# A change to a kernel

A Trainium2 kernel in raw Bass. Each change is traced through the code before it is run; then its result is given, and at the end why.

## The inputs

From the reference program:

~~~python
kernel_name = 'mk_vit_tower_cls_d1_tok_img256_r4_f965d7'
~~~

The reference program's inputs, by name, type and shape:

~~~text
x: float32 [32, 64, 64, 3]
cls_tok: float32 [1, 1, 64]
L0_tok_fc0_w: float32 [3, 32]
L0_tok_fc0_b: float32 [32]
L0_tok_sw0: float32 [32, 32, 20, 20]
L0_tok_cw0: float32 [32, 32]
L0_tok_cb0: float32 [32]
L0_tok_sw1: float32 [32, 32, 20, 20]
L0_tok_cw1: float32 [32, 32]
L0_tok_cb1: float32 [32]
L0_tok_sw2: float32 [32, 32, 20, 20]
L0_tok_cw2: float32 [32, 32]
L0_tok_cb2: float32 [32]
L0_tok_sw3: float32 [32, 32, 20, 20]
L0_tok_cw3: float32 [32, 32]
L0_tok_cb3: float32 [32]
L0_tok_fc1_w: float32 [32, 64]
L0_tok_fc1_b: float32 [64]
L0_tok_fc2_w: float32 [64, 1]
L0_tok_fc2_b: float32 [1]
L0_attn_w_qkv: float32 [64, 192]
L0_attn_b_qkv: float32 [192]
L0_attn_w_proj: float32 [64, 64]
L0_attn_b_proj: float32 [64]
L0_ffn_gate_w: float32 [64, 64]
L0_ffn_lattice_weights: float32 [64, 64, 64]
L0_ffn_out_w: float32 [64, 64]
L0_ffn_out_b: float32 [64]
L0_ffn_ln_g: float32 [64]
L0_ffn_ln_b: float32 [64]
~~~

## The kernel

This version passes the check below. Parts that the changes do not touch are left out, as marked.

~~~python
from contextlib import ExitStack
import concourse.bass as bass
from concourse import mybir
NIMG, GRID, CH, MODES, LAYERS = 32, 64, 32, 20, 4
FC = 64
RI = 2
B4 = 4
NG = 4
GIMG = B4 * NG
PASSES = NIMG // GIMG
PIX = GRID * GRID
BANK = 512
KYG = MODES // B4
KXD = MODES // B4
MIXB = KYG * KXD
KOUT = RI * MODES
Q = 32
OCT = 8
NOCT = GIMG // OCT
ROUNDS = GIMG // 2
SPW = KYG * KOUT
N_MIX = (MIXB + 3) // 4
SETS = 2
# ... lines 24 to 29 stand in the diff
DH0 = CH + 1
EH0 = DH0 + KOUT
TABLE = EH0 + 4 * Q
ROWN = 64
TOK = GRID + 1
HEADS, HD = 8, 8
EXPERTS, TOPK = 64, 6
RADIUS = 32
EH = EXPERTS // 2
EPS = 1e-5
NT = NIMG * TOK
BC = 4
NC = NIMG // BC
CT = BC * TOK
NZ = 5
ZT = NT // NZ
VH = HD + 1
LW = EXPERTS + 2
SENTINEL = -3.0e38
LB = 8
LK = NIMG // LB
PAIRS = EXPERTS // 2
OUTPUT_AT = [84, 104, 136]
PROJECT_AT = [n + 2 * i for n in OUTPUT_AT for i in range(LB // BC)]
ADD_AT = [n + 2 for n in PROJECT_AT]
CENTRE_AT = [n + 6 for n in OUTPUT_AT]
FINISH_AT = [n + 12 for n in OUTPUT_AT]
ZR = 6
LN_STEP = 13
ROWS_AT, CHOICE_AT, PARTS_AT = 26, 32, 40
TAIL_STEPS = 52
CHOICE_PAIRS = [None] + [[first + s * span // 12 for s in range(13)] for first, span in ((0, 12), (13, 14), (28, 12))]
def rows_step(i):
    if i <= ROWS_AT + 5 * BC:
        return (i - ROWS_AT) // BC if i >= ROWS_AT and (i - ROWS_AT) % BC == 0 else None
    return 6 + (i - ROWS_AT - 22) // 2 if i in (ROWS_AT + 22, ROWS_AT + 24) else None
SELECTED = EXPERTS // 16
LAG = 3
TAIL_LOADS = 13
CONST_LOADS = 8
F32, BF16 = mybir.dt.float32, mybir.dt.bfloat16
ALU = mybir.AluOpType
ACT = mybir.ActivationFunctionType
AX = mybir.AxisListType
class Count:
    def __init__(self, sem, per_turn, unit=1, credit=0):
        self.sem, self.stride, self.unit, self.credit = sem, per_turn * unit, unit, credit
class Steps:
    def __init__(self, eng):
        self.eng, self.turn = eng, 0
    def wait(self, count, done):
        value = self.turn * count.stride + done * count.unit + count.credit
        if value > 0:
            self.eng.wait_ge(count.sem, value)
    def next(self):
        self.turn += 1
def vit_kernel(nc, coords_w, coords_c, expand0, fc0_t, tables, spec_w, fc1_w, fc1_b, fc2_w, fc2_b,
               w_qkv, b_qk, b_v, w_proj, b_proj, gate_w, w_expert, out_w, out_b, ln_g, ln_b, cls_rows,
               head_mask, outside, band4, dft_w, idft_w, ident_in,
               spec_scr, hid_scr, out):
    ctx = ExitStack()
    with ctx:
        def sb(name, shape, dt=F32):
            return ctx.enter_context(nc.sbuf_tensor(name, shape, dt))
        def sem(name):
            return ctx.enter_context(nc.semaphore(name))
        X = sb("X", [128, NG, B4, 4, 4, GRID])
        XC = sb("XC", [128, GIMG, 2, GRID])
        WORK = sb("WORK", [128, 2 * 5120])
        SPEC = sb("SPEC", [128, KYG, MODES, RI * GIMG])
        SW = sb("SW", [128, RING, B4, MODES * CH])
        MIXED = sb("MIXED", [128, MIXB * 128])
# ... lines 102 to 108 stand in the diff
        G = work[:, 0:8192].rearrange("p (s b h o v) -> p s b h o v", s=2, b=B4, o=CH, v=2)
        MODE = [m.rearrange("p (y k o) -> p y k o", y=2, o=2 * CH)
                for m in (work[:, 8192:8192 + 2 * MODES * CH], spec_mem[:, 0:2 * MODES * CH])]
        FH = work[:, 4096:8192].rearrange("p (r n) -> p r n", n=BANK)
        HO = work[:, 8192:10240].rearrange("p (a b) -> p a b", a=4)
        DW = sb("DW", [128, 2, 2 * Q])
        EW = sb("EW", [128, 3 * GRID])
        ident = sb("ident", [128, 128])
        TABLES = sb("TABLES", [128, LAYERS, TABLE])
        E0 = sb("E0", [128, OCT, 128])
        F0 = sb("F0", [CH, OCT, Q])
        W0 = sb("W0", [128, OCT, CH])
        W1 = sb("W1", [128, FC])
        B1 = sb("B1", [128, 1])
        W2 = sb("W2", [128, CH])
        B2 = sb("B2", [128, 1])
        WQKVZ, WP = sb("WQKV", [128, 3 * GRID]), sb("WP", [GRID, GRID])
        WQKV = WQKVZ[0:GRID]
        BQK, BV, BP = sb("BQK", [GRID, 2]), sb("BV", [TOK, GRID]), sb("BP", [TOK, GRID])
        GATE, WO, OB = sb("GATE", [GRID, EXPERTS]), sb("WO", [128, GRID]), sb("OB", [TOK, GRID])
        LNG, LNB = sb("LNG", [TOK, GRID]), sb("LNB", [TOK, GRID])
        HM = sb("HM", [GRID, HEADS])
        OUTSIDE = sb("OUTSIDE", [TOK, TOK])
        BAND4 = sb("BAND4", [TOK, 4 * TOK])
        T1 = work[:, 0:5120].rearrange("p (s a b) -> p s a b", s=2, a=KOUT)
# ... lines 134 to 144 stand in the diff
        piece_used = Count(sem("weights_piece_used"), KYG, credit=KYG - 1)
        piece_in = [Count(sem(f"weights_piece_loaded{i}"), SLOT.count(i), unit=64) for i in range(RING)]
        stored = [Count(sem(f"modes_stored{g}"), 1, unit=16) for g in range(NG)]
        straight_in = Count(sem("first_modes_copied"), 1, unit=16 * 2 * KXD)
        loaded = [None] + [Count(sem(f"modes_loaded{g}"), 1, unit=32) for g in range(1, NG)]
        ih_full, g_ready = Count(sem("inverse_rows_full"), 2 * NG), Count(sem("inverse_rows_ready"), 4 * NG, credit=4)
        x_full, x_ready = Count(sem("x_full"), 4 * NG, credit=16), Count(sem("x_ready"), 4 * NG, credit=16)
        c0_full, z0_ready = Count(sem("coords_columns_full"), 1), Count(sem("coords_rows_on_partitions"), NOCT)
        s0_full, s0_ready = Count(sem("coords_spectrum_full"), 1), Count(sem("coords_spectrum_ready"), 1)
        w0_full, w0_ready = Count(sem("fc0_pointwise_full"), 1), Count(sem("fc0_pointwise_ready"), 1)
        xw_in, xc_in = Count(sem("coords_pixels_loaded"), 1, unit=16), Count(sem("coords_loaded"), 1, unit=16)
        fc1_full, fc1_ready = Count(sem("fc1_full"), NF), Count(sem("fc1_ready"), NF)
        fc2_full, fc2_ready = Count(sem("fc2_full"), GIMG), Count(sem("fc2_ready"), GIMG)
        ho_out = Count(sem("hidden_stored"), NG, unit=128)
        arena = X[:].rearrange("p g b q c w -> p (g b q c w)")
        H = arena[0:TOK, 0:2048].rearrange("p (b d) -> p b d", b=NIMG)
        Y = arena[0:TOK, 2048:6144].rearrange("p (b t d) -> p b t d", b=NIMG, t=2)
        TMP = arena[0:TOK, 6144:8192].rearrange("p (b d) -> p b d", b=NIMG)
        YT = arena[:, 8192:8192 + NT]
        QTW = arena[:, 10272:10272 + NT + 128]
        QT = QTW[0:GRID, 0:NT]
        KT = arena[0:GRID, 12352:12352 + NT]
        V = T1[0:TOK, 0].rearrange("p a b -> p (a b)")[:, 0:NIMG * HEADS * VH].rearrange("p (b h e) -> p b h e", b=NIMG, h=HEADS)
        VZ = T1[:, 0].rearrange("p a b -> p (a b)")
        O = T1[0:TOK, 1].rearrange("p a b -> p (a b)")[:, 0:2048].rearrange("p (b d) -> p b d", b=NIMG)
        modes_mem = TR.rearrange("p r a b c -> p (r a b c)")
        sw_mem = SW[:].rearrange("p a b c -> p (a b c)")
        KMZ = sw_mem[:, 8320:8320 + 2 * HEADS * CT].rearrange("p (r h t) -> p r h t", r=2, h=HEADS)
        KM = KMZ[0:GRID]
        HT = HEADS * TOK
        PR = sw_mem[0:TOK, 0:4 * HT].rearrange("p (r h t) -> p r h t", r=4, h=HEADS)
        PTZ = sw_mem[:, 4 * HT:6 * HT].rearrange("p (r h t) -> p r h t", r=2, h=HEADS)
        PT = PTZ[0:TOK]
        NV = TMP
        OT = MIXED[0:GRID, 0:2 * CT].rearrange("p (r t) -> p r t", r=2)
        LG = arena[0:TOK, 14272:14272 + NIMG * LW].rearrange("p (b e) -> p b e", b=NIMG)
        LR = MIXED[0:TOK, 640:640 + NIMG * LW].rearrange("p (b e) -> p b e", b=NIMG)
# ... lines 182 to 231 left out
        SPR = [PSALL[:, 2 * i:2 * i + 2, 0:4 * TOK] for i in range(2)]
        PTP = PSALL[:, 4:6, 0:4 * TOK]
        def straight(eng, d, x):
            at = 64 * x + RI * B4 * d
            eng.dma_start(MODE[0][at:at + RI * B4].rearrange("p y k o -> p y (k o)"),
                          MIXED[NG * x:128:2 * NG, d * MODES * CH:(d + 1) * MODES * CH]
                          ).then_inc(straight_in.sem, 16)
# ... lines 239 to 249 left out
        def tail_tensor(pe):
            pe.wait_ge(tail_w, 16 * TAIL_LOADS)
            pe.wait_ge(wide_zeroed, 1)
            def transposes(c, src, width, dst, full):
                for i in range(BC):
                    m = pe.transpose(dst[0:width, i * TOK:(i + 1) * TOK], src(c * BC + i), ident[0:TOK, 0:TOK])
# ... lines 256 to 278 left out
            for i in range(6):
                pe.matmul(PS[7], ident[:], TABLES[:, :, 0:128], start=True, stop=True)
# ... lines 281 to 310 left out
            def turn_probs(b):
# ... lines 312 to 314 left out
                for h in range(HEADS):
                    m = pe.transpose(PTP[0:TOK, h // 4, h % 4 * TOK:(h % 4 + 1) * TOK], PR[:, b % 4, h, :],
                                     ident[0:TOK, 0:TOK])
# ... lines 318 to 338 left out
            def gate_rows(c):
                if c == 0:
                    pe.wait_ge(pj_ready, (ROWS_AT - 5) // BC)
                elif c == 1:
                    pe.wait_ge(pj_ready, (ROWS_AT - 5) // BC + 1)
                elif c == 2:
# ... lines 345 to 357 left out
            def score_rows(c):
# ... lines 359 to 364 left out
                for i in range(BC):
                    b = c * BC + i
                    for g in range(2):
                        m = pe.transpose(PS[6 + g][0:3 * EH, i * TOK:(i + 1) * TOK],
                                         SC3[b // LB % 2][:, b % LB, g].rearrange("p t e -> p (t e)"), ident[0:TOK, 0:TOK])
# ... lines 370 to 404 left out
            def expert_products(n):
# ... lines 406 to 409 left out
                for i in range(2):
                    m = pe.matmul(PS[4 + z % 2][64 * i:64 * i + GRID, 0:ZT], WE[:, ep + i, :], ZX[:, (n + i) % ZR, :],
                                  start=(ep == 0), stop=(ep == PAIRS - 2), tile_position=(0, 64 * i), skip_group_check=True)
# ... lines 413 to 438 left out
        def tail_scalar(act):
            act.wait_ge(tail_w, 16 * TAIL_LOADS)
            def feature_rows(c, rows, done):
                act.wait_ge(yt_full, done + c + 1)
                nc.scalar.copy(YT[0:rows, c * CT:(c + 1) * CT], PS[c % 2][0:rows, 0:CT]).then_inc(yt_ready, 1)
# ... lines 444 to 485 left out
            def high_part(c):
                t = slice(c * CT, (c + 1) * CT)
                act.wait_ge(st_full, c + 1)
                nc.scalar.copy(PARTS3[0:3 * EH, :, t], PSALL[0:3 * EH, 6:8, 0:CT]).then_inc(high_ready, 1)
# ... lines 490 to 555 left out
        def tail_pool(pool):
# ... lines 557 to 561 left out
            pool.wait_ge(mix_full.sem, PASSES * LAYERS * mix_full.stride)
# ... lines 563 to 593 left out
            for i in range(TAIL_STEPS):
# ... lines 595 to 599 left out
                if i < 3 * SELECTED:
                    r, e = EH * (i // SELECTED), i % SELECTED * 8
                    pool.wait_ge(sub_ready, i + 1)
                    nc.gpsimd.tensor_copy(SEL[r:r + EH].rearrange("p a n -> p (a n)").rearrange("p (e n) -> p e n", e=EH)[:, e:e + 8],
                                          ident[r:r + EH, r + e:r + e + 8].unsqueeze(2).broadcast_to([EH, 8, GRID])
# ... lines 605 to 655 left out
        def tail_vector(dve):
# ... lines 657 to 663 left out
            def rows(x, n):
                return x.unsqueeze(1).broadcast_to([TOK, n, GRID])
# ... lines 666 to 683 left out
            def in_head(m):
                if m in (9, 10):
                    if m == 9:
                        dve.wait_ge(fc1_full.sem, fc1_full.stride + GIMG)
# ... lines 688 to 694 left out
            def tail():
# ... lines 696 to 700 left out
                for c in range(NC):
# ... lines 702 to 709 left out
                    nc.vector.tensor_tensor(V[:, c * BC:(c + 1) * BC, :, 0:HD],
                                            heads(PS[4][0:TOK, 0:BC * GRID].rearrange("p (b d) -> p b d", b=BC)),
                                            heads(rows(BV[:], BC)), ALU.add).then_inc(v_ready, 1)
# ... lines 713 to 754 left out
                def rest(c):
                    t = slice(c * CT, (c + 1) * CT)
                    dve.wait_ge(high_ready, c + 1)
                    nc.vector.tensor_tensor(REST[0:2 * EH, :, t], PSALL[0:2 * EH, 6:8, 0:CT], PARTS3[0:2 * EH, :, t], ALU.subtract
# ... lines 759 to 821 left out
                for n in range(0, NZ * PAIRS, 2):
# ... lines 823 to 826 left out
                    nc.vector.tensor_tensor(ZX[:, n % ZR:n % ZR + 2, :], PSALL[:, n % 4:n % 4 + 2, 0:ZT],
# ... lines 828 to 848 left out
                link(nc.vector.tensor_tensor(TMP[:, a], TMP[:, a], rows(LNG[:], LB), ALU.mult))
# ... lines 850 to 853 left out
        def _(sp):
            def load_coords(p):
                sp.dma_start(COORDS.rearrange("p s h u c v -> p (s h u c v)"), coords_w[p]).then_inc(xw_in.sem, 16)
                sp.dma_start(XC[:].rearrange("p b c w -> p (b c w)"), coords_c[p]).then_inc(xc_in.sem, 16)
            load_coords(0)
            for dst, src in [(DW, dft_w), (TABLES, tables)]:
                sp.dma_start(dst[:], src).then_inc(first_consts, 16)
            for dst, src in [(E0, expand0), (F0, fc0_t), (EW, idft_w), (ident, ident_in),
# ... lines 862 to 880 left out
            def layer(p, l):
# ... lines 882 to 888 left out
                for n in range(1, NG):
                    sp.dma_start(spec_scr[n].rearrange("x j m -> j x m"),
                                 MIXED[n:128:NG].rearrange("j (x m) -> j x m", x=KXD)).then_inc(stored[n].sem, 16)
                for n in range(1, NG):
                    turn.wait(stored[n], 1)
# ... lines 894 to 896 left out
            def load_pieces(l):
                for kxd in range(RING):
                    load_piece(kxd, l)
            load_pieces(0)
            for p in range(PASSES):
                for l in range(LAYERS):
                    layer(p, l)
                    if l == LAYERS - 1 and p + 1 < PASSES:
                        turn.wait(ih_full, 6)
                        load_coords(p + 1)
                    turn.next()
                    if l + 1 < LAYERS or p + 1 < PASSES:
                        load_pieces((l + 1) % LAYERS)
                for n in range(NG):
                    if p == PASSES - 1 and n == 1:
                        sp.wait_ge(ho_out.sem, ho_out.stride)
                        sp.dma_start(H[0:1], cls_rows).then_inc(h_in, 16)
                        sp.dma_start(H[1:TOK, 0:GIMG], hidden_tokens[:, 0:GIMG]).then_inc(h_in, 16)
                    if p == PASSES - 1 and n == NG - 1:
                        sp.wait_ge(ho_out.sem, ho_out.stride + 128 * n)
                        sp.dma_start(H[1:TOK, GIMG:NIMG - B4], hidden_tokens[:, GIMG:NIMG - B4]).then_inc(middle_h_in, 16)
                    passes.wait(fc2_ready, B4 * (n + 1))
                    for d in range(4):
                        for q in range(2):
                            sp.dma_start(
                                hid_scr[p, n].rearrange("b (j q d n) -> q d j b n", j=2, q=2, d=4)[q, d],
                                HO[Q * d:Q * d + 2, :, 256 * q:256 * q + 256]).then_inc(ho_out.sem, 16)
                passes.next()
            sp.wait_ge(ho_out.sem, PASSES * NG * 128)
            tail_sync(sp)
        @block.tensor
        def _(pe):
            pe.sem_inc(piece_used.sem, piece_used.credit)
            pe.sem_inc(x_full.sem, x_full.credit)
            pe.wait_ge(psum_zeroed, 1)
            pe.wait_ge(first_consts, 32)
            pe.wait_ge(consts, 16 * CONST_LOADS)
            turn, cols, passes, firsts = Steps(pe), Steps(pe), Steps(pe), Steps(pe)
            def dft_columns(banks, pixels):
                for i in range(2):
                    for h in range(2):
# ... lines 938 to 954 stand in the diff
                        m = pe.matmul(bank[64 * y:64 * y + 64, at + kyg * KOUT:at + kyg * KOUT + ROWN],
                                      z[:, 2 * kyg + y].rearrange("p c v -> p (c v)"), TABLES[:, l, DH0:DH0 + ROWN],
                                      start=True, stop=True, skip_group_check=True, tile_position=(0, 64 * y))
# ... lines 958 to 981 stand in the diff
                        m = pe.matmul(PS[3][Q * p:Q * p + Q, i * CH:(i + 1) * CH], F0[:, i, :], TABLES[0:CH, 0, 0:CH],
                                      start=True, stop=True, tile_position=(0, Q * p))
                m.then_inc(w0_full.sem, 1)
            def first_rows(s):
                firsts.wait(z0_ready, s + 1)
                m = dft_rows(0, PS[2], s * SPW, ZC[:, s])
                if s == NOCT - 1:
                    m.then_inc(s0_full.sem, 1)
            def first_expand(r):
                if r == 0:
                    firsts.wait(s0_ready, 1)
                    firsts.wait(w0_ready, 1)
                if r >= 2:
                    turn.wait(sp_ready, r - 1)
                for i in range(2 * r, 2 * r + 2):
                    m = pe.matmul(PS[2 + r % 2][:, i % 2 * SPW:(i % 2 + 1) * SPW], E0[:, i % OCT, :],
                                  S0[:, i // OCT * SPW:(i // OCT + 1) * SPW], start=True, stop=True)
                m.then_inc(sp_full.sem, 1)
                if r == ROUNDS - 1:
                    firsts.next()
            def mix():
                for blk in range(MIXB):
                    kxd, kyg, job = blk // KYG, blk % KYG, blk // 4
                    if blk == 0:
                        turn.wait(sp_ready, ROUNDS)
                    if kyg == 0:
                        turn.wait(piece_in[SLOT[kxd]], SLOT[:kxd + 1].count(SLOT[kxd]))
                    if blk % 4 == 0 and job >= 2:
                        turn.wait(mix_ready, job - 1)
                    for q in range(B4):
                        c = (4 * kyg + q) * CH
                        m = pe.matmul(mix_bank[job % 2][32 * q:32 * q + RI * GIMG, (blk % 4) * 128:(blk % 4 + 1) * 128],
                                      SPEC[:, kyg, 4 * kxd + q, :], pieces[SLOT[kxd]][:, :, c:c + CH],
                                      start=True, stop=True, tile_position=(0, 32 * q))
                    if kyg == KYG - 1:
                        m.then_inc(piece_used.sem, 1)
                    if blk % 4 == 3 or blk == MIXB - 1:
                        if kyg == KYG - 1:
                            m = pe.matmul(mix_bank[job % 2][32 * q:32 * q + RI * GIMG, (blk % 4) * 128:(blk % 4 + 1) * 128],
                                          SPEC[:, kyg, 4 * kxd + q, :], pieces[SLOT[kxd]][:, :, c:c + CH],
                                          start=True, stop=True, tile_position=(0, 32 * q))
                        m.then_inc(mix_full.sem, 1)
            def inverse_rows(l, n, y):
                if n == 0 and y == 0:
                    turn.wait(mix_ready, N_MIX)
                    turn.wait(straight_in, 1)
                elif y == 0:
                    turn.wait(loaded[n], 1)
                if n or y:
                    turn.wait(g_ready, 4 * n + 2 * y)
                for a, b in ((0, 8), (8, MODES // 2)):
                    for z in range(2):
                        for x in range(2):
                            m = pe.matmul(PSALL[64 * z:64 * z + 64, 4 + 2 * x + a // 8, 0:(b - a) * 2 * CH],
                                          TABLES[64 * x:64 * x + 64, l, EH0 + 64 * z:EH0 + 64 * z + 64],
                                          MODE[n % 2][64 * x:64 * x + 64, y, a:b, :],
                                          start=True, stop=True, tile_position=(64 * x, 64 * z))
                m.then_inc(ih_full.sem, 1)
            def pointwise(l, n, t):
                for half in range(2):
                    if n or t:
                        turn.wait(x_ready, 2 * (2 * n + t) - 1 + half)
                    elif l == 0:
                        passes.wait(xc_in, 1)
                    for z in range(2):
                        p, bank = 2 * z + half, PS[2 * half + z]
                        row = slice(Q * p, Q * p + Q)
                        for q in range(4):
                            col = slice(Q * q, Q * q + Q)
                            if l == 0:
                                pe.matmul(bank[col, :], W0[row, SETS * q + t, :],
                                          XC[row, n * B4:(n + 1) * B4].rearrange("p b c w -> p (b c w)"),
                                          start=True, stop=True, skip_group_check=True, tile_position=(Q * p, Q * q))
                            else:
                                pe.matmul(bank[col, :], TABLES[row, l, 0:CH],
                                          X[row, n, :, q, 2 * t:2 * t + 2, :].rearrange("p b c w -> p b (c w)"),
                                          start=True, stop=True, skip_group_check=True, tile_position=(Q * p, Q * q))
            def image_columns(n, t, p, b):
                for c in range(2):
                    h = 4 * (2 * p + t)
                    for z in range(2):
                        m = pe.matmul(PS[2 * p + z][:, 2 * b * GRID:(2 * b + 2) * GRID],
                                      G[64 * z:64 * z + 64, n % 2, b, h:h + 4, :, c].rearrange("p q o -> p (q o)"),
                                      EW[64 * z:64 * z + 64, (1 - c) * GRID:(3 - c) * GRID],
                                      start=False, stop=True, skip_group_check=True, tile_position=(64 * z, 0))
                return m
            def first_columns(l):
                for y in range(2):
                    for x in range(2):
                        turn.wait(g_ready, 2 * y + x + 1)
                        for p in range(2):
                            m = image_columns(0, 0, p, 2 * x + y)
                            if y and x:
                                m.then_inc(x_full.sem, 1)
                        if y == 0 and x == 0:
                            inverse_rows(l, 0, 1)
            def inverse_columns(n, t):
                for p in range(2):
                    for y in range(2):
                        for x in range(2):
                            if t == 0 and p == 0:
                                turn.wait(g_ready, 4 * n + 2 * y + x + 1)
                            m = image_columns(n, t, p, 2 * x + y)
# ... lines 1085 to 1091 stand in the diff
                    cols.next()
                mix()
                pointwise(l, 0, 0)
                keep_busy(3)
                inverse_rows(l, 0, 0)
# ... lines 1097 to 1103 stand in the diff
                            pointwise(l, n, t)
                        if n or t:
                            inverse_columns(n, t)
                        else:
                            first_columns(l)
                        if n + 1 < NG:
                            inverse_rows(l, n + 1, t)
            first_columns_dft()
            first_pointwise()
            for s in range(NOCT):
                first_rows(s)
            for r in range(ROUNDS):
                first_expand(r)
            for p in range(PASSES):
                layer(p, 0)
                turn.next()
                for l in range(1, LAYERS):
                    layer(p, l)
                    turn.next()
                turn.wait(x_ready, 0)
                turn.wait(g_ready, 0)
                for m0 in range(GIMG + 1):
                    if m0 < GIMG:
                        for d in range(4):
                            k = 2 * m0 + d // 2
                            if d == 0 and m0 == 0 and p + 1 < PASSES:
                                firsts.wait(z0_ready, NOCT)
                            if d % 2 == 0 and k >= 2:
                                passes.wait(fc1_ready, k - 1)
                            for j in range(2):
                                m = pe.matmul(PS[4 + d][FC * j:FC * (j + 1), :], W1[Q * d:Q * d + Q, :],
                                              X[Q * d:Q * d + Q, m0 // B4, m0 % B4, 2 * j:2 * j + 2].rearrange("p q c w -> p (q c w)"),
                                              start=True, stop=True, tile_position=(Q * d, FC * j))
                            if d % 2:
                                m.then_inc(fc1_full.sem, 1)
                    if m0:
# ... lines 1140 to 1142 left out
                        for i in range(FB):
                            m = pe.matmul(PS[(m0 - 1) % 2][32 * i:32 * i + 32, :], W2[:], FH[:, (m0 - 1) % 2 * FB + i, :],
                                          start=True, stop=True, tile_position=(0, 32 * i))
                        m.then_inc(fc2_full.sem, 1)
                    if p + 1 < PASSES:
# ... lines 1148 to 1151 left out
                        if EXPAND_AT <= m0 < EXPAND_AT + ROUNDS:
                            first_expand(m0 - EXPAND_AT)
                passes.wait(fc2_ready, GIMG)
# ... lines 1155 to 1157 left out
        def _(act):
            act.sem_inc(x_ready.sem, x_ready.credit)
            turn, passes, firsts = Steps(act), Steps(act), Steps(act)
            def spectrum(r, banks):
                turn.wait(sp_full, r + 1)
                nc.scalar.copy(
                    SPEC[:].rearrange("p k m (r y x n) -> p n x y (k m) r", r=RI, x=2, n=NG)[:, r // 2, r % 2],
                    banks[r % 2][:, 0:2 * SPW].rearrange("p (b n r) -> p b n r", b=2, r=RI)
                ).then_inc(sp_ready.sem, 1)
            def mixed(p, l):
                for j in range(N_MIX):
                    turn.wait(mix_full, j + 1)
                    w = min(BANK, MIXB * 128 - j * BANK)
                    nc.scalar.copy(MIXED[:, j * BANK:j * BANK + w].rearrange("p (n o v) -> p n v o", o=CH, v=2),
                                   mix_bank[j % 2][:, 0:w].rearrange("p (n v o) -> p n v o", o=CH, v=2)).then_inc(mix_ready.sem, 1)
                turn.wait(mix_ready, N_MIX)
                if l == 0 and p:
                    act.wait_ge(ho_out.sem, p * ho_out.stride)
                for x in range(2):
                    straight(act, KXD - 1, x)
            def activated(l, n, t, p):
                turn.wait(x_full, 4 * n + 2 * t + p + 1)
                nc.scalar.activation(
                    X[:, n].rearrange("p b (z d) c w -> p d z b (c w)", z=2)[:, p, :, :, 2 * t * GRID:2 * (t + 1) * GRID],
                    PSALL[:, 2 * p:2 * p + 2, :].rearrange("p z (b n) -> p z b n", b=B4),
                    ACT.Gelu, bias=TABLES[:, l, BIAS:BIAS + 1]).then_inc(x_ready.sem, 1)
            def first_spectrum():
                firsts.wait(s0_full, 1)
                nc.scalar.copy(S0[:], PS[2][:, 0:NOCT * SPW]).then_inc(s0_ready.sem, 1)
                firsts.next()
            def layer(p, l):
                if l:
                    for r in range(ROUNDS):
                        spectrum(r, spec_bank)
                mixed(p, l)
                for n in range(NG):
                    for t in range(SETS):
                        for d in range(2):
# ... lines 1196 to 1202 stand in the diff
                    turn.next()
                for m in range(GIMG):
                    for e in range(2):
                        k = 2 * m + e
                        passes.wait(fc1_full, k + 1)
                        if m >= 2 and e == 0:
                            passes.wait(fc2_full, m - 1)
                        s = k % 4 * 2
                        nc.scalar.activation(FH[:, s:s + 2, :], PSALL[:, 4 + 2 * e:6 + 2 * e, :], ACT.Gelu, bias=B1[:, 0:1]
                                             ).then_inc(fc1_ready.sem, 1)
                    if p + 1 < PASSES:
# ... lines 1214 to 1220 stand in the diff
        def _(dve):
            for i in range(8):
                z = nc.vector.memset(PS[i], 0.0)
            z.then_inc(psum_zeroed, 1)
            dve.sem_inc(g_ready.sem, g_ready.credit)
            dve.wait_ge(first_consts, 32)
# ... lines 1227 to 1243 stand in the diff
                    rows_onto_partitions(ZC[:, s], 4, s).then_inc(z0_ready.sem, 1)
            def first_weights():
                firsts.wait(w0_full, 1)
                nc.vector.tensor_copy(W0[:].rearrange("p a b -> p (a b)"), PS[3][:, 0:OCT * CH]).then_inc(w0_ready.sem, 1)
                firsts.next()
            def inverse_rows_out(n, y, x):
                if x == 0:
                    turn.wait(ih_full, 2 * n + y + 1)
                    if n >= 2 and y == 0:
                        turn.wait(x_full, 4 * (n - 1))
                nc.vector.transpose(G[:, n % 2, 2 * x + y].rearrange("p h o v -> p o h v"),
                                    PSALL[:, 4 + 2 * x:6 + 2 * x, :].rearrange("p k (h o v) -> p (k h) o v", o=CH, v=2)
                                    .rearrange("p h o v -> p o h v")
# ... lines 1257 to 1277 stand in the diff
            for p in range(PASSES):
                layer(0)
                turn.next()
                for l in range(1, LAYERS):
                    layer(l)
                    turn.next()
                    cols.next()
                if p + 1 < PASSES:
                    first_rows_onto_partitions()
                for m in range(GIMG):
                    if m % 4 == 0 and m:
                        passes.wait(ho_out, m // 4)
                    if m == 1 and p + 1 < PASSES:
                        first_weights()
                    if p == PASSES - 1:
                        in_head(m)
                    passes.wait(fc2_full, m + 1)
                    nc.vector.tensor_scalar(HO[:, m % 4, :], PS[m % 2], B2[:, 0:1], None, ALU.add
                                            ).then_inc(fc2_ready.sem, 1)
                if p + 1 < PASSES:
                    passes.wait(ho_out, NG)
                passes.next()
            tail()
        @block.gpsimd
        def _(pool):
            nc.gpsimd.memset(WQKVZ[GRID:128], 0.0).then_inc(wide_zeroed, 1)
            pool.wait_ge(wide_zeroed, 1)
            nc.gpsimd.memset(SW[:], 0.0).then_inc(ring_zeroed, 1)
            pool.wait_ge(ring_zeroed, 1)
            for dst, src in [(WQKVZ[0:GRID], w_qkv), (BQK, b_qk), (BV, b_v), (WP, w_proj), (BP, b_proj), (GATE, gate_w),
                             (WO, out_w), (OB, out_b), (LNG, ln_g), (LNB, ln_b), (HM, head_mask),
                             (OUTSIDE, outside), (BAND4, band4)]:
                pool.dma_start(dst[:], src).then_inc(tail_w, 16)
            tail_pool(pool)
def row_of(layer, p, q, c):
    return 16 * p + 4 * q + c if layer % 2 else 4 * p + 16 * q + c
def constants():
# ... lines 1315 to 1320 left out
    dft_w = np.zeros((4, Q, 2, RI, Q))
    for h in range(2):
        dft_w[:, :, h, 0, 0:MODES], dft_w[:, :, h, 1, 0:MODES] = cos[Q * h:Q * h + Q], -sin[Q * h:Q * h + Q]
# ... lines 1324 to 1330 left out
    idft_w = np.zeros((2, RI, Q, GRID))
    idft_w[:, 0, 0:MODES], idft_w[:, 1, 0:MODES] = twice * cos.T, -twice * sin.T
    rows = np.zeros((LAYERS, 128, KOUT + 4 * Q), f)
    for l in range(LAYERS):
        forward = [row_of(l, p, 2 * half + q, c) for half in range(2) for p in range(4) for q in range(2) for c in range(4)]
        forward = np.array(forward).reshape(2, Q)
        inverse = [row_of(l, 2 * half + p, q, 2 * t + c)
                   for half in range(2) for p in range(2) for t in range(SETS) for q in range(4) for c in range(2)]
        inverse = np.array(inverse).reshape(2, Q)
        rows[l, :, 0:KOUT] = dft_h[:, forward].transpose(1, 0, 2, 3, 4).reshape(128, KOUT)
        back = idft_h[:, :, inverse].transpose(0, 1, 2, 4, 3).reshape(KOUT, 4 * Q)
        rows[l, 0:KOUT, KOUT:], rows[l, 64:64 + KOUT, KOUT:] = back, back
    band = (np.abs(np.subtract.outer(np.arange(TOK), np.arange(TOK))) <= RADIUS).astype(f)
    return {
        "dft_w": dft_w.reshape(128, 2, 2 * Q).astype(f), "rows": rows,
        "head_mask": np.kron(np.eye(HEADS, dtype=f), np.ones((HD, 1), f)),
        "outside": 1 - band, "band4": np.tile(band * f(HD ** -0.5), (1, 4)),
        "idft_w": np.pad(idft_w.reshape(128, GRID), ((0, 0), (GRID, GRID))).astype(f), "ident": np.eye(128, dtype=f),
    }
def layout(inputs):
# ... lines 1351 to 1354 left out
    rows = d.pop("rows")
    xa = np.ones((NIMG, 4, 4, 4, 4, GRID), np.float32)
    xa[:, 0:3] = a["x"].reshape(NIMG, 4, 4, 4, GRID, 3).transpose(0, 5, 1, 2, 3, 4)
    xc = xa.reshape(PASSES, GIMG, 4, 4, 4, SETS, 2, GRID)
    xa = xa.reshape(PASSES, NOCT, OCT, 4, 4, 4, 2, 2, 2, Q)
    d["coords_w"] = xa.transpose(0, 5, 9, 1, 8, 4, 6, 2, 3, 7).reshape(PASSES, 128, NOCT * 1024)
    d["coords_c"] = xc.transpose(0, 4, 3, 5, 2, 1, 6, 7).reshape(PASSES, 128, GIMG * 128)
    fc0 = np.concatenate([tok["fc0_w"], tok["fc0_b"][None]], 0)
    f0 = np.zeros((CH, OCT, OCT, 4), np.float32)
    e0 = np.zeros((4, OCT, 4, OCT, 4, CH), np.float32)
# ... lines 1365 to 1368 left out
    d["fc0_t"] = f0.reshape(CH, OCT, Q)
    e0 = e0.reshape(2, 2, OCT, 4, OCT, 2, 2, CH).transpose(0, 2, 3, 1, 4, 5, 7, 6)
    d["expand0"] = e0.reshape(128, OCT, 128)
    table = np.zeros((128, LAYERS, TABLE), np.float32)
    for l in range(LAYERS):
        table[:, l, 0:CH], table[:, l, BIAS] = np.tile(tok[f"cw{l}"].T, (4, 1)), np.tile(tok[f"cb{l}"], 4)
        table[:, l, DH0:] = rows[l]
    d["tables"] = table
    sw = np.stack([tok[f"sw{i}"] for i in range(LAYERS)])
    sw = sw.reshape(LAYERS, CH, CH, KXD, B4, KYG, B4)
    d["spec_w"] = sw.transpose(0, 3, 6, 1, 5, 4, 2).reshape(LAYERS, KXD, B4, CH, MODES * CH)
    d["fc1_w"] = np.tile(tok["fc1_w"], (B4, 1))
    d["fc1_b"] = np.tile(tok["fc1_b"], 2)[:, None]
    w2 = np.zeros((128, CH), np.float32)
# ... lines 1383 to 1396 left out
INS = ["coords_w", "coords_c", "expand0", "fc0_t", "tables", "spec_w", "fc1_w", "fc1_b", "fc2_w", "fc2_b",
       "w_qkv", "b_qk", "b_v", "w_proj", "b_proj", "gate_w", "w_expert", "out_w", "out_b", "ln_g", "ln_b", "cls_rows",
       "head_mask", "outside", "band4", "dft_w", "idft_w", "ident"]
def program(nc, arrays):
    args = [nc.dram_tensor(f"in_{n}", arrays[n].shape, F32, kind="ExternalInput").ap() for n in INS]
    args.append(nc.dram_tensor("spec_scr", (NG, KXD, B4 * RI * B4, MODES * CH), F32).ap())
    args.append(nc.dram_tensor("hid_scr", (PASSES, NG, B4, PIX), F32).ap())
# ... lines 1404 to 1413 left out
~~~

## The check

Each version is built for the chip and then run in the instruction-level simulator with its race detector on. The run must end, and the outputs must be finite and agree with the reference within bounds. A version can fail by a data race, a semaphore race, a deadlock, NaN or inf, wrong values, a read of memory that it has not written, or a refusal by the build. The simulator fills memory that was never written with NaN and refuses most reads of bytes that still belong to an earlier tile. The race detector takes semaphore waits and drains, with what follows from them, as order. Queue order serves between TensorE's matmuls and transposes, except in the row-tile case below; on another engine it does not order a compute instruction's write after an earlier compute instruction's read, whatever the distance. It also counts as data races, when nothing orders them, two engines on one PSUM bank and 32-partition quadrant, reads included; two matmuls from different row tiles of one tiling mode into one bank and quadrant; and two Pool instructions in which different Q7 cores both read or both write the same 16 partitions, the cores being counted from each operand's start partition. A wait on an engine's compute instruction covers its earlier compute instructions. Most reads of SBUF or PSUM bytes last written under another tensor's name are refused, padding included.

## Change 1, to the kernel above

~~~diff
--- before.py
+++ after.py
@@ -24,6 +24,13 @@
 RING = 5
 SLOT = [0, 1, 2, 3, 4]
 LAST = MODES - B4
+EARLY, XP_RING = 3, 6
+PIXELS_IN_INVERSE = [[], [], [], [], [0, 1], [2], [], [3, 4, 5, 6]]
+PIXELS_AFTER = [[], [7], [8], [9], [10], [11], [12], [13], [14], [15], [], [], [], [], [], []]
+def pair_of(k):
+    return (0, 4, 6)[(k - 2) % 3]
+def columns_done(k):
+    return max(k, 1)
 FB = 4
 EXPAND_AT = 4
 BIAS = CH
@@ -102,7 +109,10 @@
         S0 = sb("S0", [128, NOCT * SPW])
         work, spec_mem = WORK[:], SPEC[:].rearrange("p a b c -> p (a b c)")
         pieces = [SW[:, i] for i in range(RING)]
-        XP = work[:, 0:4096].rearrange("p (s h u c v) -> p s h u c v", s=4, h=2, c=CH, v=2)
+        pixel_homes = ([MIXED[:, 1024 * i:1024 * i + 1024] for i in range(EARLY)]
+                       + [work[:, 1024 * i:1024 * i + 1024] for i in range(XP_RING)])
+        XP = [(pixel_homes[k] if k < EARLY else pixel_homes[EARLY + (k - EARLY) % XP_RING])
+              .rearrange("p (h u c v) -> p h u c v", h=2, c=CH, v=2) for k in range(GIMG)]
         Z = [work[:, at:at + 1024].rearrange("p (y c v) -> p y c v", c=CH, v=2) for at in (8192, 9216, 6144, 7168)]
         COORDS = work[:, 8192:10240].rearrange("p (s h u c v) -> p s h u c v", s=NOCT, h=2, c=CH, v=2)
         ZC = work[:, 0:2048].rearrange("p (s y c v) -> p s y c v", s=NOCT, c=CH, v=2)
@@ -134,11 +144,12 @@
         TR = work[:, 5120:10240].rearrange("p (r a b c) -> p r a b c", r=2, a=B4, b=MODES)
         PSALL = ctx.enter_context(nc.psum_tensor("PSALL", [128, 8, BANK], F32))
         PS = [PSALL[:, i, :] for i in range(8)]
-        w_bank, spec_bank, mix_bank = PS[0:4], PS[4:6], PS[6:8]
+        spec_bank, mix_bank = PS[2:4], PS[6:8]
         first_consts, consts = sem("columns_dft_loaded"), sem("consts_loaded")
         psum_zeroed, ring_zeroed = sem("psum_zeroed"), sem("weights_ring_zeroed")
         NF = GIMG * FB // 2
-        xp_ready, c_full = Count(sem("pixels_on_partitions"), GIMG), Count(sem("columns_full"), ROUNDS)
+        xp_ready, c_full = Count(sem("pixels_on_partitions"), GIMG), Count(sem("columns_full"), columns_done(GIMG - 1))
+        half_full = Count(sem("first_half_columns_full"), GIMG - 2)
         z_ready = Count(sem("rows_on_partitions"), GIMG)
         sp_full, sp_ready = Count(sem("sp_full"), ROUNDS), Count(sem("sp_ready"), ROUNDS)
         mix_full, mix_ready = Count(sem("mix_full"), N_MIX), Count(sem("mix_ready"), N_MIX)
@@ -938,17 +949,35 @@
                         for j in range(2):
                             for p in range(4):
                                 m = pe.matmul(banks[p][64 * j:64 * j + 64, 256 * i:256 * i + 256], DW[Q * p:Q * p + Q, h, :],
-                                              pixels[Q * p:Q * p + Q, i, h, 4 * j:4 * j + 4].rearrange("p u c v -> p c u v"),
+                                              pixels[i][Q * p:Q * p + Q, h, 4 * j:4 * j + 4].rearrange("p u c v -> p c u v"),
                                               start=(h == 0), stop=(h == 1), skip_group_check=True, tile_position=(Q * p, 64 * j))
                 return m
-            def columns(r):
-                cols.wait(xp_ready, 2 * r + 2)
-                if r == 1:
-                    turn.wait(x_ready, 0)
-                elif r:
-                    cols.wait(z_ready, 2 * r)
-                s = 2 * r % 4
-                dft_columns(w_bank if r else PS[4:8], XP[:, s:s + 2]).then_inc(c_full.sem, 1)
+            def two_columns():
+                cols.wait(xp_ready, 2)
+                dft_columns(PS[4:8], XP[0:2]).then_inc(c_full.sem, 1)
+            def columns(s):
+                if s < GIMG:
+                    cols.wait(xp_ready, s + 1)
+                    if s == 2:
+                        turn.wait(x_ready, -1)
+                    else:
+                        cols.wait(z_ready, max(s - 2, 2))
+                if s > 2:
+                    cols.wait(half_full, s - 2)
+                for h in range(2):
+                    for j in range(2):
+                        for image, p in ((s, 0), (s, 2), (s - 1, 1), (s - 1, 3)):
+                            if 2 <= image < GIMG:
+                                m = pe.matmul(PS[pair_of(image) + p // 2][64 * j:64 * j + 64, p % 2 * 256:p % 2 * 256 + 256],
+                                              DW[Q * p:Q * p + Q, h, :],
+                                              XP[image][Q * p:Q * p + Q, h, 4 * j:4 * j + 4].rearrange("p u c v -> p c u v"),
+                                              start=(h == 0), stop=(h == 1), skip_group_check=True, tile_position=(Q * p, 64 * j))
+                                if image == s:
+                                    first = m
+                if s < GIMG:
+                    first.then_inc(half_full.sem, 1)
+                if s > 2:
+                    m.then_inc(c_full.sem, 1)
             def dft_rows(l, bank, at, z):
                 for kyg in range(KYG):
                     for y in range(2):
@@ -958,24 +987,23 @@
                 return m
             def rows(l, k):
                 r = k // 2
-                cols.wait(z_ready, max(k + 1, 2))
+                cols.wait(z_ready, k + 1)
                 if k % 2 == 0:
                     if r < 2:
-                        turn.wait(g_ready, 0)
+                        turn.wait(x_ready, 0)
                     else:
                         turn.wait(sp_ready, r - 1)
                 m = dft_rows(l, spec_bank[r % 2], k % 2 * SPW, Z[k % 4])
                 if k % 2:
                     m.then_inc(sp_full.sem, 1)
             def forward(l):
-                for r in range(ROUNDS):
-                    rows(l, 2 * r)
-                    if r + 1 < ROUNDS:
-                        columns(r + 1)
-                    rows(l, 2 * r + 1)
+                for s in range(2, GIMG + 1):
+                    columns(s)
+                    rows(l, s - 2)
+                rows(l, GIMG - 1)
             def first_columns_dft():
                 firsts.wait(xw_in, 1)
-                dft_columns(PS[4:8], COORDS).then_inc(c0_full.sem, 1)
+                dft_columns(PS[4:8], [COORDS[:, i] for i in range(NOCT)]).then_inc(c0_full.sem, 1)
             def first_pointwise():
                 for i in range(OCT):
                     for p in range(4):
@@ -1085,7 +1113,7 @@
                     m.then_inc(x_full.sem, 1)
             def keep_busy(count):
                 for i in range(count):
-                    pe.matmul(spec_bank[0][:, :], ident[:], work[:, 0:BANK], start=True, stop=True)
+                    pe.matmul(PS[4], ident[:], work[:, 0:BANK], start=True, stop=True)
             def layer(p, l):
                 if l:
                     forward(l)
@@ -1097,7 +1125,7 @@
                 for n in range(NG):
                     for t in range(SETS):
                         if n == NG - 1 and t and l < LAYERS - 1:
-                            columns(0)
+                            two_columns()
                         if n == NG - 1 and t and l == LAYERS - 1 and p + 1 < PASSES:
                             first_columns_dft()
                         if n or t:
@@ -1196,7 +1224,7 @@
                             activated(l, n, t, d)
             first_spectrum()
             for r in range(ROUNDS):
-                spectrum(r, PS[2:4])
+                spectrum(r, spec_bank)
             for p in range(PASSES):
                 for l in range(LAYERS):
                     layer(p, l)
@@ -1214,7 +1242,7 @@
                         if m == 2:
                             first_spectrum()
                         if EXPAND_AT <= m < EXPAND_AT + ROUNDS:
-                            spectrum(m - EXPAND_AT, PS[2:4])
+                            spectrum(m - EXPAND_AT, spec_bank)
                 passes.next()
             tail_scalar(act)
         @block.vector
@@ -1227,17 +1255,30 @@
             turn, cols, passes, firsts = Steps(dve), Steps(dve), Steps(dve), Steps(dve)
             def pixels_onto_partitions(k):
                 n, b = k // B4, k % B4
-                if k == 0:
-                    turn.wait(x_full, 12 - 4 * NG)
-                turn.wait(x_ready, 4 * (n + 1) - 4 * NG)
-                if k >= 4:
-                    cols.wait(c_full, (k - 4) // 2 + 1)
-                nc.vector.transpose(XP[:, k % 4].rearrange("p h u c v -> p (h u) v c"),
+                if k < EARLY + 4:
+                    turn.wait(x_ready, 4 * (n + 1))
+                    if k == 0:
+                        turn.wait(straight_in, 1)
+                        for g in range(1, NG):
+                            turn.wait(stored[g], 1)
+                    if k == EARLY:
+                        turn.wait(x_full, 12)
+                else:
+                    turn.wait(x_ready, 4 * (n + 1) - 4 * NG)
+                    if k == EARLY + 4:
+                        turn.wait(x_full, 0)
+                    if k >= EARLY + XP_RING:
+                        cols.wait(c_full, columns_done(k - XP_RING))
+                nc.vector.transpose(XP[k].rearrange("p h u c v -> p (h u) v c"),
                                     X[:, n, b].rearrange("p q c (h w) -> p h (q c) w", h=2)).then_inc(xp_ready.sem, 1)
             def rows_onto_partitions(z, bank, b):
                 return nc.vector.transpose(
                     z.rearrange("p y c v -> p c y v"),
                     PSALL[:, bank:bank + 4, 256 * b:256 * b + 256].rearrange("p k (c g) -> p c k g", c=CH))
+            def image_rows_onto_partitions(z, bank):
+                return nc.vector.transpose(
+                    z.rearrange("p y c v -> p c y v"),
+                    PSALL[:, bank:bank + 2, :].rearrange("p b (k c g) -> p c (b k) g", k=2, c=CH))
             def first_rows_onto_partitions():
                 firsts.wait(c0_full, 1)
                 for s in range(NOCT):
@@ -1257,21 +1298,23 @@
                                     ).then_inc(g_ready.sem, 1)
             def layer(l):
                 if l:
-                    for k in range(4):
-                        pixels_onto_partitions(k)
-                    for r in range(ROUNDS):
-                        cols.wait(c_full, r + 1)
-                        if r >= 2:
-                            turn.wait(sp_full, r - 1)
-                        for i in range(2):
-                            rows_onto_partitions(Z[(2 * r + i) % 4], 0 if r else 4, i).then_inc(z_ready.sem, 1)
-                        if 2 * r + 4 < GIMG:
-                            pixels_onto_partitions(2 * r + 4)
-                            pixels_onto_partitions(2 * r + 5)
+                    for k in range(GIMG):
+                        cols.wait(c_full, columns_done(k))
+                        if k < 2:
+                            rows_onto_partitions(Z[k], 4, k).then_inc(z_ready.sem, 1)
+                        else:
+                            if k >= 4:
+                                turn.wait(sp_full, (k - 4) // 2 + 1)
+                            image_rows_onto_partitions(Z[k % 4], pair_of(k)).then_inc(z_ready.sem, 1)
+                        for i in PIXELS_AFTER[k]:
+                            pixels_onto_partitions(i)
                 for n in range(NG):
                     for y in range(2):
                         for x in range(2):
                             inverse_rows_out(n, y, x)
+                        if l + 1 < LAYERS:
+                            for k in PIXELS_IN_INVERSE[2 * n + y]:
+                                pixels_onto_partitions(k)
             in_head, tail = tail_vector(dve)
             first_rows_onto_partitions()
             first_weights()
~~~

### Trace

1. The diff, hunk by hunk.
- Constants: adds `EARLY, XP_RING = 3, 6`, two schedules of pixel transposes, `pair_of` (banks 0, 4, 6) and `columns_done`.
- `XP`: one view per image. Images 0-2 lie in `MIXED[:, 0:3072]`, images 3-15 in six 1024-column slots of `work[:, 0:6144]`.
- Banks and counts: `w_bank` goes, `spec_bank` becomes `PS[2:4]`, `c_full` counts 15 a turn, `half_full` is new with 14.
- TensorE columns: `two_columns` handles images 0 and 1 in `PS[4:8]`. `columns(s)` interleaves row tiles p = 0, 2 of image s with p = 1, 3 of image s-1.
- `rows`, `forward`: changed waits and order. `first_columns_dft` takes a list.
- `keep_busy` names `PS[4]`. ScalarE `spectrum` takes `spec_bank`.
- VectorE: new waits in `pixels_onto_partitions`, new `image_rows_onto_partitions`, and images 0-6 move into the previous layer's inverse loop.

2. Do the counts match? `xp_ready` gets 7 + 9 = 16. `c_full` gets 1 from `two_columns` plus s = 3..16, which is 15 = `columns_done(15)`. Image k ≥ 2 completes in `columns(k+1)` at count k, the value VectorE waits for. `half_full` rises for s = 2..15, 14 in all. VectorE's `cols.next()` runs only after layers 1-3, so `cols` is at the same turn in layer l's inverse and layer l+1's forward. All agree.

3. Row tiles in one bank. The output is `PS[pair_of(image) + p // 2]`, so p = 0 and p = 1 share a bank and quadrants. The Trainium skill, "PSUM — Partial Sum Buffer", states that different row tiles must be synchronised there by software.
- `columns(3)`: image 3 uses banks 4, 5 and image 2 uses banks 0, 1, four distinct banks.
- Image s-1's p = 0, 2 were written in `columns(s-1)`. `cols.wait(half_full, s - 2)` orders them: `columns(2)` gives count 1 and `columns(3)` waits for 1. `first` is the last matmul of image s, and a wait covers earlier ones.
- Accumulation: p = 0's group ends before p = 1's `start=True` clears the bank's bits, and that same page says only bits are cleared, so the data stay.

4. Bank reuse against VectorE and ScalarE reads.
- Image 2, banks 0/1: `x_ready, -1` is 15 of the previous turn's 16 activations. The 15th (n=3, t=1, d=0) reads banks 0-1; the 16th reads banks 2-3.
- Image 3, banks 4/5, and image 4, banks 6/7: `z_ready` 2 covers the reads of images 0 and 1 from banks 4-7.
- Image 5, banks 0/1: `z_ready` 3 covers image 2. Image 15: `z_ready` 13 covers image 12, same pair 4.
- `rows(l, 0)` into bank 2 waits `x_ready, 0`, which covers the 16th activation.
- `mix` into banks 6/7 follows `rows(l, 15)`, which waits `z_ready` 16.

No bank is touched by two engines without a wait between them.

5. Early homes in `MIXED`. Image 0 waits on `straight_in` and `stored[1..3]`, the DMAs that read `MIXED`, so the overwrite is ordered. Images 1 and 2 follow on the same queue behind those waits. The next writer, ScalarE `mixed`, waits `mix_full`, which follows the column matmuls on TensorE. `x_ready, 4 * (n + 1)` for n = 0 needs the four activations of group 0. Those depend on `g_ready` up to 4 only, while images 0 and 1 are issued after (n=2, y=0), so no cycle forms.

6. Homes in `work` against `G`. `G[:, 0]` is columns 0:4096 and `G[:, 1]` is 4096:8192.
- Images 3-6 take 0:4096. `x_full, 12` covers `inverse_columns` of n = 2, the last TensorE reader of `G[:, 0]`.
- Image 7 takes 4096:5120 and waits `x_full, 0` in the next turn, covering all reads of `G[:, 1]`. Image 8 follows behind it.
- Image 9 reuses image 3's slot with `c_full` 3. Image 15 reuses image 9's with `c_full` 9.
- VectorE's own earlier writes of `G` are ordered through `g_ready`, then TensorE, then `x_full`.

These overwrites are each held by a semaphore.

7. `Z` slots. `Z[0]`, `Z[1]` at 8192:10240 overlap `MODE[0]`. Its last reader, `inverse_rows(l, 2, 1)`, precedes `two_columns` on TensorE, and `c_full` 1 covers it. For k ≥ 4, `sp_full, (k - 4) // 2 + 1` covers `rows(k-4)`.

`Z[2]`, `Z[3]` at 6144:8192 overlap `G[:, 1]`, images b = 2, 3. `Z[2]` waits `c_full` 2, posted by `columns(3)`, which is issued after the previous layer's last `inverse_columns`. The wait covers those earlier matmuls.

8. Does the new order deadlock? VectorE in the previous layer ends with `inverse_rows_out(3, 1, ·)` and images 3-6.
- `inverse_rows_out(3, 0, 0)` needs `ih_full` 7 and `x_full` 8. TensorE reaches `inverse_rows(l, 3, 0)` after `inverse_columns(2, 0)`, which needs `g_ready` 9..12.
- `g_ready` 11 and 12 come after images 0 and 1 on VectorE, whose waits were met in step 5.
- Image 3's `x_full` 12 comes from `inverse_columns(2, 1)`, issued before `inverse_rows(l, 3, 1)`.
- `two_columns` needs `xp_ready` 2, available since (2, 0).
- Forward: for s from 3 to 15, `columns(s)` needs image s and `z_ready` max(s-2, 2). Image 7 is issued after k = 1, image 9 after k = 3 (needs `columns(4)`), image 15 after k = 9.
- VectorE k ≥ 2 waits `c_full` k from `columns(k+1)`, which for k < 15 needs `z_ready` max(k-1, 2). `rows(k-1)` after it needs `z_ready` k, from VectorE step k-1.
- VectorE k = 4 needs `sp_full` 1 from `rows(1)`, issued after `columns(3)`. The last, k = 15, needs `columns(16)` and `sp_full` 6.

Every wait points backwards.

9. `two_columns` against VectorE's reads of banks 4-7. It is issued at n = 3, t = 1, after `inverse_columns(3, 0)`, which waited `g_ready` 13..16. All `inverse_rows_out` reads are finished.

10. The removed wait `turn.wait(g_ready, 0)` in `rows` protected banks 4/5, which step 9 now covers. `spectrum` writes `SPEC`, which holds `MODE[1]`; `sp_full` still follows its TensorE readers.

11. `keep_busy` writes bank 4 and reads `work[:, 0:512]`, image 15's slot ((15-3) % 6 = 0), written under `WORK` and waited for in `columns(15)`. Bank 4's last VectorE read, image 15, is covered by `z_ready` 16. Later `G[:, 0]` writes wait `ih_full`, which follows. `pointwise(l, 0, 0)` writes banks 2/3 with no wait of its own; `mix` waited `sp_ready, ROUNDS` first, which covers the `spectrum` reads.

12. Layout. The old read gave `p c k g` with k the bank of row tile p. The new view `"p b (k c g) -> p c (b k) g"` has b stride 512 and k stride 256, so `(b k)` merges to index 2b + k = p, matching `p // 2` and `p % 2 * 256`. With 256 = 32 × 8, the shape is [128, 32, 4, 8], as before. The `XP` views keep their shape and fp32 type; no allocation grows. `X` group 0 is read early, and its next write by `activated` waits `x_full`, after `xp_ready`.

13. Weighing. No fault was found in counts, banks, homes or layout. The riskiest new access is image s-1's p = 1, 3 matmuls into the banks that row tiles p = 0, 2 wrote one call earlier, closed by `cols.wait(half_full, s - 2)`. Next is the overwrite of `MIXED`, closed by the `straight_in` and `stored[g]` waits. The version is expected to pass.

Verdict before the run: it passes the check (chance of passing: 77 in 100).

### Result

The version passed the check. It also gave the right result on a Trainium2 chip.

## Why change 1 passed

A near version failed with a data race:

~~~text
PsumBankConflict: PSUM bank conflict (core 0): PE WRITE(PSALL) and the earlier PE WRITE(PSALL) both use PSUM bank 4, partitions 0-31, and nothing orders them: the earlier instruction is PE instruction #9 and engine PE is only synchronized with PE instructions through #0. PSUM collision: two Tensor Engine matmuls from different row tiles (stationary operands at SBUF partitions 0 and 32, tiling mode 32x64) write the same PSUM bank quadrant (partitions 0-63 and 0-63) without ordering. The PE array runs different row tiles of one tiling mode concurrently; on trn2 this is NRT error 1004 (PSUM_COLLISION) at 4 or more fp32 columns per matmul and silently wrong sums at 1-2 columns.
[cut]
~~~

From that version to this one (the hunks that bear on the fault; 5 others are left out):

~~~diff
--- before.py
+++ after.py
@@ -26,7 +26,10 @@
 LAST = MODES - B4
 EARLY, XP_RING = 3, 6
-PAIR = [4, 6, 0]
 PIXELS_IN_INVERSE = [[], [], [], [], [0, 1], [2], [], [3, 4, 5, 6]]
-PIXELS_AFTER = [[7], [8], [9, 10], [11, 12], [13, 14], [15], [], []]
+PIXELS_AFTER = [[], [7], [8], [9], [10], [11], [12], [13], [14], [15], [], [], [], [], [], []]
+def pair_of(k):
+    return (0, 4, 6)[(k - 2) % 3]
+def columns_done(k):
+    return max(k, 1)
 FB = 4
 EXPAND_AT = 4
@@ -146,5 +149,6 @@
         psum_zeroed, ring_zeroed = sem("psum_zeroed"), sem("weights_ring_zeroed")
         NF = GIMG * FB // 2
-        xp_ready, c_full = Count(sem("pixels_on_partitions"), GIMG), Count(sem("columns_full"), ROUNDS)
+        xp_ready, c_full = Count(sem("pixels_on_partitions"), GIMG), Count(sem("columns_full"), columns_done(GIMG - 1))
+        half_full = Count(sem("first_half_columns_full"), GIMG - 2)
         z_ready = Count(sem("rows_on_partitions"), GIMG)
         sp_full, sp_ready = Count(sem("sp_full"), ROUNDS), Count(sem("sp_ready"), ROUNDS)
@@ -940,21 +944,39 @@
             pe.wait_ge(consts, 16 * CONST_LOADS)
             turn, cols, passes, firsts = Steps(pe), Steps(pe), Steps(pe), Steps(pe)
-            def dft_columns(pairs, pixels):
-                for half in range(2):
+            def dft_columns(banks, pixels):
+                for i in range(2):
                     for h in range(2):
                         for j in range(2):
-                            for i, p in ((0, half), (0, 2 + half), (1, 1 - half), (1, 3 - half)):
-                                m = pe.matmul(PS[pairs[i] + p // 2][64 * j:64 * j + 64, p % 2 * 256:p % 2 * 256 + 256],
-                                              DW[Q * p:Q * p + Q, h, :],
+                            for p in range(4):
+                                m = pe.matmul(banks[p][64 * j:64 * j + 64, 256 * i:256 * i + 256], DW[Q * p:Q * p + Q, h, :],
                                               pixels[i][Q * p:Q * p + Q, h, 4 * j:4 * j + 4].rearrange("p u c v -> p c u v"),
                                               start=(h == 0), stop=(h == 1), skip_group_check=True, tile_position=(Q * p, 64 * j))
                 return m
-            def columns(r):
-                cols.wait(xp_ready, 2 * r + 2)
-                if r == 1:
-                    turn.wait(x_ready, -1)
-                if r:
-                    cols.wait(z_ready, 2 * r - 1)
-                dft_columns([PAIR[2 * r % 3], PAIR[(2 * r + 1) % 3]], XP[2 * r:2 * r + 2]).then_inc(c_full.sem, 1)
+            def two_columns():
+                cols.wait(xp_ready, 2)
+                dft_columns(PS[4:8], XP[0:2]).then_inc(c_full.sem, 1)
+            def columns(s):
+                if s < GIMG:
+                    cols.wait(xp_ready, s + 1)
+                    if s == 2:
+                        turn.wait(x_ready, -1)
+                    else:
+                        cols.wait(z_ready, max(s - 2, 2))
+                if s > 2:
+                    cols.wait(half_full, s - 2)
+                for h in range(2):
+                    for j in range(2):
+                        for image, p in ((s, 0), (s, 2), (s - 1, 1), (s - 1, 3)):
+                            if 2 <= image < GIMG:
+                                m = pe.matmul(PS[pair_of(image) + p // 2][64 * j:64 * j + 64, p % 2 * 256:p % 2 * 256 + 256],
+                                              DW[Q * p:Q * p + Q, h, :],
+                                              XP[image][Q * p:Q * p + Q, h, 4 * j:4 * j + 4].rearrange("p u c v -> p c u v"),
+                                              start=(h == 0), stop=(h == 1), skip_group_check=True, tile_position=(Q * p, 64 * j))
+                                if image == s:
+                                    first = m
+                if s < GIMG:
+                    first.then_inc(half_full.sem, 1)
+                if s > 2:
+                    m.then_inc(c_full.sem, 1)
             def dft_rows(l, bank, at, z):
                 for kyg in range(KYG):
@@ -976,12 +998,11 @@
                     m.then_inc(sp_full.sem, 1)
             def forward(l):
-                for r in range(ROUNDS):
-                    if r + 1 < ROUNDS:
-                        columns(r + 1)
-                    rows(l, 2 * r)
-                    rows(l, 2 * r + 1)
+                for s in range(2, GIMG + 1):
+                    columns(s)
+                    rows(l, s - 2)
+                rows(l, GIMG - 1)
             def first_columns_dft():
                 firsts.wait(xw_in, 1)
-                dft_columns(PAIR[0:2], [COORDS[:, i] for i in range(NOCT)]).then_inc(c0_full.sem, 1)
+                dft_columns(PS[4:8], [COORDS[:, i] for i in range(NOCT)]).then_inc(c0_full.sem, 1)
             def first_pointwise():
                 for i in range(OCT):
~~~

The weakest place is `columns(s)`: its output `PS[pair_of(image) + p // 2]` puts row tiles p = 0 and 1 in one bank and the same quadrants. The deciding rule is in the message and in the Trainium skill, "PSUM — Partial Sum Buffer": matmuls from different row tiles of one tiling mode into one bank and quadrant need explicit synchronisation, and queue order does not supply it.

The near version's `dft_columns` wrote `PS[pairs[i] + p // 2]` inside `for half in range(2)` with no wait between halves. With `PAIR[0:2]` = 4, 6 in `first_columns_dft`, half 0 sends p = 0 to bank 4 and half 1 sends p = 1 there. Counting four matmuls per (h, j) from 1, #9 is h = 1, j = 0, p = 0, partitions 0-63. The message's stationary partition 32, bank 4 and partitions 0-63 make the other write p = 1, j = 0, which reaches bank 4 only in half 1.

The passing version restores one bank per row tile (`banks[p]`) in `dft_columns`. In `columns(s)` the p = 1, 3 matmuls come one call after p = 0, 2, behind `cols.wait(half_full, s - 2)`, which `first.then_inc(half_full.sem, 1)` raises 14 times a turn. The chip run gave the right result; no chip run of the near version is shown.

The trace in hindsight. Step 3 decided it: it found p = 0 and 1 sharing a bank and closed it with `cols.wait(half_full, s - 2)`.

Step 2 is false in "`cols` is at the same turn in layer l's inverse and layer l+1's forward": VectorE's `cols.next()` follows `layer(l)`, so for l = 1, 2 the next forward is one turn later. Images 0-6 use no `cols` wait, so nothing breaks.

Step 11's "no wait of its own" is false for l = 0, where `pointwise` has `passes.wait(xc_in, 1)`; there `keep_busy` reads `ZC` bytes, not image 15's slot.

Step 7 leaned on the left-out reload of `MODE[0]` without saying so; the pass settles it.

To carry over. When a change packs matmul outputs of different row tiles (`tile_position` rows 0 and 32) into one PSUM bank, list bank, quadrant, row tile and tiling mode for each matmul and find a wait or an explicit drain between any two row tiles of one tiling mode that share a bank and quadrant. Check every caller of the shared helper, the first one in the program included.
